# A change to a kernel

A Trainium2 kernel in raw Bass. Each change is traced through the code before it is run; then its result is given, and at the end why.

## The inputs

The reference program's inputs, by name, type and shape:

~~~text
L0_attn_x: float32 [16, 512, 128]
L0_attn_Wq: float32 [128, 128]
L0_attn_bq: float32 [128]
L0_attn_Wk: float32 [128, 128]
L0_attn_bk: float32 [128]
L0_attn_Wv: float32 [128, 128]
L0_attn_bv: float32 [128]
L0_attn_Wo: float32 [128, 128]
L0_attn_bo: float32 [128]
L0_attn_orf: float32 [32, 8]
L0_ffn_gate_W: float32 [128, 8]
L0_ffn_gate_b: float32 [8]
L0_ffn_W1: float32 [8, 128, 512]
L0_ffn_b1: float32 [8, 512]
L0_ffn_W2: float32 [8, 512, 128]
L0_ffn_b2: float32 [8, 128]
L0_c: float32 [16, 128]
L0_wmod: float32 [128, 768]
~~~

## The kernel

This version passes the check below. Parts that the changes do not touch are left out, as marked.

~~~python
from contextlib import ExitStack
import numpy as np
import concourse.bass as bass
from concourse import mybir
F32 = mybir.dt.float32
BF16 = mybir.dt.bfloat16
F32R = mybir.dt.float32r
I32 = mybir.dt.int32
ACT = mybir.ActivationFunctionType
ALU = mybir.AluOpType
AX = mybir.AxisListType
B, L, D = 16, 512, 128
NH, DH, M = 16, 8, 32
E, DFF = 8, 512
P = 128
LT = L // P
NT = B * LT
NC = NH * M // P
CW = D // NC
FC = DFF // P
NBLK = NT + E - 1
U = 8
R4 = 4
TURNS = -(-NBLK // U)
REST = NBLK - (TURNS - 1) * U
KNOWN = B - 3
EARLY = (KNOWN * L - E * (P - 1) + P - 1) // P // U * U
PITCH = NT * P + P
PADROW = E * PITCH
H2, X2, GT, ID, PW = 0, D, 2 * D, 3 * D, 3 * D + 8
NOROW = 1 << 20
FEPS = 1e-6
LNEPS = 1e-5
GMIN = 0.25
WB1, WB2 = DFF, DFF + FC
WB = WB2 + D
KP = P + 2
ROWS = 4
GA, SB, CB, GB = range(ROWS)
W_K, W_Q, W_V, W_O = (i * P for i in range(4))
W_ORF = 4 * P
W_GATE = W_ORF + P
W_BIAS = W_GATE + CW
W_CT = W_BIAS + 3
W_END = W_CT + B
C_ID, C_MASK, C_TRI, C_NORM = 0, P, 2 * P, 3 * P
C_PREF = C_NORM + P
C_LIST = C_PREF + E
C_NUM = C_LIST + E
C_PAD = C_NUM + LT
C_P = C_PAD + 1
C_END = C_P + 1
R_BO, R_GB = 0, D
R_END = R_GB + E
class Batch:
    def __init__(self, i, r):
        self.i, self.r = i, r
        self.v, self.half, self.par = 2 * i + r, i + r // 2, r % 2
    def __add__(self, n):
        return Batch(self.i, self.r + n)
def over_batches(eng, batch):
    batch(Batch(0, 0), first=True)
    batch(Batch(0, 1), second=True)
    batch(Batch(0, 2))
    with eng.Fori(1, B // 2 - 2) as i:
        batch(Batch(i, 1))
        batch(Batch(i, 2))
    batch(Batch(B // 2 - 2, 1), ahead=False)
    batch(Batch(B // 2 - 2, 2), ahead=False)
    batch(Batch(B // 2 - 1, 1), ahead=False, last=True)
class Steps:
    def __init__(self, eng, sem, base):
        self.eng, self.sem, self.base, self.n = eng, sem, base, 0
    def mark(self, instruction):
        instruction.then_inc(self.sem, 1)
        self.n += 1
    def wait(self):
        self.eng.wait_ge(self.sem, self.base + self.n)
def build(nc, x, weights, consts, rows, wmod, firsts, w2, out):
    lists = nc.dram_tensor("experts_lists", [PADROW + P, PW], F32).ap()
    mods = nc.dram_tensor("modulation_rows", [B, ROWS * D], F32).ap()
    with ExitStack() as ctx:
        def sb(name, shape, dt=F32):
            return ctx.enter_context(nc.sbuf_tensor(name, shape, dt))
        def pb(name):
            return ctx.enter_context(nc.psum_tensor(name, [P, 512], F32))
        def sem(name):
            return ctx.enter_context(nc.semaphore(name))
        xall = sb("xall", [P, NT, D])
        modb = sb("modb", [P, B, ROWS, D])
        wsb = sb("wsb", [P, W_END])
        csb = sb("csb", [P, C_END])
        rsb = sb("rsb", [P, R_END])
        firsts_sb = sb("firsts_sb", [P, E * WB])
        w2sb = sb("w2sb", [P, E * DFF])
        feat_w = sb("feat_w", [P, P])
        bv_cols = sb("bv_cols", [P, D])
        ones32 = sb("ones32", [P, CW])
        mhalf = sb("mhalf", [P, 2 * LT])
        padding = sb("padding", [P, PW])
        qf = sb("qf", [P, NC, L])
        wmod_sb = qf[:, :, :].rearrange("p c l -> p (c l)")[:, 0:6 * D]
        silu = sb("silu", [P, 3, B])
        modrow = sb("modrow", [B, ROWS, D])
        gsign = sb("gsign", [B, 2, D])
        ca1 = sb("ca1", [P, B])
# ... lines 107 to 151 left out
        endblk = sb("endblk", [P, E])
        done = sb("done", [P, E + 1])
        jump = sb("jump", [P, E])
        tab = sb("tab", [P, 2])
        tmp = sb("tmp", [P, 2, E])
        blk_e = sb("blk_e", [P, NBLK], I32)
        blk_row = sb("blk_row", [P, NBLK], I32)
        xin = [sb(f"xin{u}", [P, PW]) for u in range(U)]
        xT = [sb(f"xT{u}", [P, P]) for u in range(2)]
        firsts_c = [shared[:, u * WB2:(u + 1) * WB2] for u in range(R4)]
        g = [qf[:, u, :] for u in range(R4)]
        kf_row = kf[:, :, :, :].rearrange("p t c k -> p (t c k)")
        yb = [kf_row[:, u * D:(u + 1) * D] for u in range(U)]
        F = [pb("ps_feat0"), pb("ps_feat1")]
        KV, G = pb("ps_kv"), pb("ps_den")
        H, I = pb("ps_out"), pb("ps_gate")
        PJ = [pb("ps_proj0"), pb("ps_proj1")]
        HID = [F[0], F[1], KV, G]
        XT = H
        Y = PJ
        QB = [F[0], F[1], PJ[0], PJ[1]]
        Q_ORDER = (2, 3, 0, 1)
        counts = [G[:, 0:E], I[:, 2 * P + LT * E:2 * P + LT * E + E]]
        TB = [G, I]
        ident = csb[:, C_ID:C_ID + P]
        mask = csb[:, C_MASK:C_MASK + P]
        norm_w = csb[:, C_NORM:C_NORM + P]
        s_w = sem("weights_in")
        s_c = sem("consts_in")
        s_r = sem("rows_in")
        s_wm = sem("wmod_in")
        s_w1 = sem("w1_in")
        s_w2 = sem("w2_in")
        s_x = [sem("x_in_even"), sem("x_in_odd")]
        s_mrow = sem("mod_rows_out")
        s_mb = sem("mod_rows_in")
        s_set = sem("setup_step")
        s_pset = sem("pool_setup")
        s_fw = sem("feature_weights")
        s_silue = sem("silu_exp")
        s_silu = sem("silu_ready")
        s_modp = sem("mod_products")
        s_modr = sem("mod_rows_ready")
        s_cols = sem("mod_columns_ready")
        s_pad = sem("padding_out")
        s_ln1 = sem("ln1_step")
        s_ln2 = sem("ln2_step")
        s_var1 = sem("var1_ready")
        s_var2 = sem("var2_ready")
        s_rstd1 = sem("rstd1_ready")
        s_shift1 = sem("shift1_ready")
        s_rstd2 = sem("rstd2_ready")
        s_xn1 = sem("xn1_ready")
        s_xn2 = sem("xn2_ready")
        s_t1 = sem("xn1_transposed")
        s_hT = sem("hT_ready")
        s_bv = sem("bv_columns_ready")
        s_bop = sem("bv_product")
        s_bo = sem("bo_row_ready")
        s_proj = sem("projections")
        s_kst = sem("k_parts")
        s_qst = sem("q_parts")
        s_v = sem("v_ready")
        s_feat = sem("feature_products")
        s_exp = sem("features_ready")
        s_kv = sem("kv_product")
        s_kvT = sem("kvT_ready")
        s_kvt = sem("kv_transposed")
        s_kvm = sem("kvm_ready")
        s_eps = sem("kveps_ready")
        s_den = sem("den_product")
        s_num = sem("num_product")
        s_denp = sem("den_ready")
# ... lines 225 to 232 left out
        s_h2 = sem("h2_ready")
        s_h2t = sem("h2_transposed")
        s_h2T = sem("h2T_ready")
        s_gb = [sem("gate_rows_even"), sem("gate_rows_odd")]
        s_lg = sem("gate_product")
        s_lgT = sem("gateT_ready")
        s_lgt = sem("gate_transposed")
        s_rt = sem("routing_step")
        s_oh = sem("onehot_ready")
        s_rank = sem("rank_products")
        s_seen = sem("seen_updated")
        s_slot = sem("slots_ready")
        s_scat = [sem("rows_scattered_even"), sem("rows_scattered_odd")]
        s_end = sem("table_step")
        s_cnt = sem("count_product")
        s_tab = sem("table_columns")
        s_tabT = sem("table_transposed")
        s_cnti = sem("counts_ready")
        s_blk = sem("block_table_ready")
        s_xin = [sem(f"block_in{u}") for u in range(U)]
        s_bt = sem("block_transposed")
        s_bT = sem("block_T_ready")
        s_fc = sem("firsts_copied")
        s_hid = sem("hidden_product")
        s_gelu = sem("hidden_ready")
        s_y = sem("result_product")
        s_yb = sem("result_ready")
        s_yst = sem("result_step")
        s_yout = [sem(f"result_out{u}") for u in range(U)]
        block = ctx.enter_context(nc.Block())
        def apart(eng):
            eng.wait_ge(s_w, 16)
        def snapped(eng, value):
            return value if isinstance(value, int) else eng.snap(value)
        @block.sync
        def _(sp):
            sp.dma_start(wsb[:], weights).then_inc(s_w, 16)
            sp.dma_start(wmod_sb, wmod).then_inc(s_wm, 16)
            sp.dma_start(csb[:], consts).then_inc(s_c, 16)
            xv = x.rearrange("b (p t) d -> b p t d", t=LT)
            def load_x(b, parity):
                sp.dma_start(xall[:, bass.ds(b * LT, LT), :], xv[bass.ds(b, 1), :, :, :])\
                    .then_inc(s_x[parity], 16)
            load_x(0, 0)
            load_x(1, 1)
            sp.dma_start(rsb[:], rows).then_inc(s_r, 16)
            sp.wait_ge(s_modr, 1)
            sp.dma_start(mods, modrow[:, :, :].rearrange("b r d -> b (r d)")).then_inc(s_mrow, 16)
            sp.wait_ge(s_mrow, 16)
            sp.dma_start(modb[:, :, :, :].rearrange("p b r d -> p (b r d)"),
                         mods.rearrange("b n -> (b n)").unsqueeze(0).to_broadcast([P, B * ROWS * D]))\
                .then_inc(s_mb, 16)
            with sp.Fori(1, B // 2) as i:
                for parity in range(2):
                    sp.wait_ge(s_x[parity], 16 * i)
                    load_x(2 * i + parity, parity)
            sp.dma_start(firsts_sb[:], firsts).then_inc(s_w1, 16)
            sp.dma_start(w2sb[:, :].rearrange("p (e c d) -> p e c d", e=E, c=FC),
                         w2.rearrange("e (c p) d -> p e c d", p=P)).then_inc(s_w2, 16)
            sp.wait_ge(s_pset, 5)
            sp.dma_start(lists[PADROW:PADROW + P, :], padding[:]).then_inc(s_pad, 16)
            def load_block(k, u):
                row = sp.value_load(blk_row[0:1, bass.ds(k, 1)], min_val=0, max_val=PADROW)
                sp.dma_start(xin[u][:], lists[bass.ds(row, P), :]).then_inc(s_xin[u], 16)
            def load_next(i, u):
                sp.wait_ge(s_yout[u], 16 * i + 16)
                load_block(i * U + (U + u), u)
            def load_turns(start, stop):
                with sp.Fori(start, stop) as i:
                    for u in range(U):
                        load_next(i, u)
            def gate_rows(i, parity):
                sp.dma_start(pay[parity][:, :, GT:GT + D],
                             modb[:, bass.ds(2 * i + parity, 1), GB, :].to_broadcast([P, LT, D]))\
                    .then_inc(s_gb[parity], 16)
            sp.wait_ge(s_mb, 16)
            for parity in range(2):
                gate_rows(0, parity)
            with sp.Fori(1, B // 2 - 1) as i:
                for parity in range(2):
                    sp.wait_ge(s_scat[parity], 16 * LT * i)
                    gate_rows(i, parity)
            sp.wait_ge(s_scat[0], 16 * LT * (B // 2 - 1))
            gate_rows(B // 2 - 1, 0)
            sp.wait_ge(s_scat[1], 16 * LT * (KNOWN // 2))
            sp.wait_ge(s_blk, 1)
            for u in range(U):
                load_block(u, u)
            sp.wait_ge(s_scat[1], 16 * LT * (B // 2 - 1))
            gate_rows(B // 2 - 1, 1)
            load_turns(0, 2)
            sp.wait_ge(s_cnti, 1)
            for e in range(E):
                load_next(2, e)
                count = sp.value_load(cnt_i[0:1, e:e + 1], min_val=0, max_val=NT * P)
                sp.dma_start(lists[bass.ds(count + e * PITCH, P), :], padding[:]).then_inc(s_pad, 16)
            load_turns(3, EARLY // U - 1)
            for n in range(2):
                sp.wait_ge(s_scat[n], 16 * LT * B // 2)
            sp.wait_ge(s_pad, 16 * (E + 1))
            sp.wait_ge(s_blk, 2)
            load_turns(EARLY // U - 1, TURNS - 2)
            for u in range(REST):
                load_next(TURNS - 2, u)
        @block.gpsimd
        def _(pool):
            g_ = nc.gpsimd
            g_.memset(mhalf[:], -0.5).then_inc(s_pset, 1)
            g_.memset(padding[:], 0.0).then_inc(s_pset, 1)
            for n in range(2):
                g_.memset(pay[n][:, :, ID:PW], 0.0).then_inc(s_pset, 1)
            def rstd1_of(n, lo=0, hi=2 * LT, b=None):
                if b is not None:
                    apart(pool)
                    pool.wait_ge(s_xn1, b.v)
                pool.wait_ge(s_var1, n)
                g_.tensor_tensor(rstd1[:, lo:hi], ve1[:, lo:hi], mhalf[:, lo:hi], ALU.pow).then_inc(s_rstd1, 1)
                apart(pool)
                pool.wait_ge(s_rstd1, n)
                g_.tensor_tensor(shift1[:, lo:hi], mv1[:, lo:hi, 0], rstd1[:, lo:hi], ALU.mult).then_inc(s_shift1, 1)
            def rstd2_of(b, rows_of=None):
                if rows_of is not None:
                    pool.wait_ge(s_gb[rows_of.par], 16 * rows_of.half + 16)
                    apart(pool)
                pool.wait_ge(s_var2, b.v + 1)
                g_.tensor_tensor(rstd2[:], ve2[:], mhalf[:, 0:LT], ALU.pow).then_inc(s_rstd2, 1)
            def gated(b, first=False):
                ga = modb[:, bass.ds(b.v, 1), GA, :]
                if not first:
                    apart(pool)
                    pool.wait_ge(s_xb, b.v)
                g_.tensor_tensor(bog[:], rsb[:, R_BO:R_BO + D], ga.squeeze(1), ALU.mult).then_inc(s_bog, 1)
                apart(pool)
                pool.wait_ge(s_bog, b.v + 1)
                pool.wait_ge(s_xn1, b.v + 1)
                xt = xall[:, bass.ds(b.v * LT, LT), :]
                g_.tensor_tensor(xt, xt, bog[:, :].unsqueeze(1).to_broadcast([P, LT, D]), ALU.add)\
                    .then_inc(s_xb, 1)
                if not first:
                    apart(pool)
                    pool.wait_ge(s_op, b.v)
                g_.tensor_tensor(wo[:], wsb[:, W_O:W_O + D], ga.squeeze(1), ALU.mult).then_inc(s_wo, 1)
            def experts_input(b):
                h2 = pay[b.par][:, :, H2:H2 + D]
                apart(pool)
                pool.wait_ge(s_xn2, b.v + 1)
                g_.tensor_tensor(h2, xn2[:], modb[:, bass.ds(b.v, 1), CB, :].to_broadcast([P, LT, D]), ALU.mult)\
                    .then_inc(s_h2m, 1)
                apart(pool)
                pool.wait_ge(s_h2m, b.v + 1)
                g_.tensor_tensor(h2, h2, modb[:, bass.ds(b.v, 1), SB, :].to_broadcast([P, LT, D]), ALU.add)\
                    .then_inc(s_h2, 1)
            def scatter(b, tiles=range(LT)):
                value = snapped(pool, b.v + 1)
                apart(pool)
                pool.wait_ge(s_slot, value)
                for t in tiles:
                    g_.indirect_dma_start(out=lists, in_=pay[b.par][:, t, :], in_offset=None,
                                          out_offset=bass.IndirectOffsetOnAxis(ap=slot[b.par][:, t:t + 1], axis=0))\
                        .then_inc(s_scat[b.par], 16)
            def batch(b, first=False, second=False, last=False, ahead=True):
                if first:
                    pool.wait_ge(s_bo, 1)
                    pool.wait_ge(s_mb, 16)
                gated(b, first)
                if ahead and b.par == 0:
                    rstd1_of(b.half + 3, b=b + 2)
                if not first:
                    rstd2_of(b + -1, rows_of=None if second else b + -2)
                    experts_input(b + -1)
                if not first and not second:
                    scatter(b + -2)
            rstd1_of(1, 0, LT)
            rstd1_of(2, LT, 2 * LT)
            over_batches(pool, batch)
            end = Batch(0, B)
            rows_out = out.rearrange("b l d -> (b l) d")
            last_row = pool.to_reg(B * L - 1)
            def store(k):
                u = k % U
                pool.wait_ge(s_yb, k + 1)
                token = xin[u][:, ID:ID + 1].bitcast(I32)
                g_.indirect_dma_start(out=rows_out, in_=yb[u], in_offset=None,
                                      out_offset=bass.IndirectOffsetOnAxis(ap=token, axis=0),
                                      bounds_check=last_row, oob_is_err=False).then_inc(s_yout[u], 16)
            pool.wait_ge(s_gb[0], 16 * (B // 2))
            between = {5: lambda: rstd2_of(end + -1, rows_of=end + -1), 6: lambda: experts_input(end + -1)}
            for t in range(LT):
                between[1 + t] = lambda t=t: scatter(end + -2, [t])
                between[U + 2 + t] = lambda t=t: scatter(end + -1, [t])
            for k in range(NBLK):
                store(k)
                if k in between:
                    between[k]()
            for u in range(U):
                pool.wait_ge(s_yout[u], 16 * (TURNS if u < REST else TURNS - 1))
        @block.scalar
        def _(act):
            a = nc.scalar
            act.wait_ge(s_w, 16)
            a.activation(silu[:, 0, :], wsb[:, W_CT:W_CT + B], ACT.Exp, scale=-1.0).then_inc(s_silue, 1)
            def normalise1(b):
                act.wait_ge(s_shift1, b.v + 1 if isinstance(b.v, int) and b.v < 2 else b.half + 2)
                if not (isinstance(b.v, int) and b.v == 0):
                    act.wait_ge(s_t1, b.v)
                for t in range(LT):
                    at = b.par * LT + t
                    ins = a.activation(xn1[:, t, :], xall[:, bass.ds(b.v * LT + t, 1), :].squeeze(1), ACT.Identity,
                                       bias=shift1[:, at:at + 1], scale=rstd1[:, at:at + 1])
                ins.then_inc(s_xn1, 1)
            def modulate(b):
                act.wait_ge(s_t1, b.v + 1)
                a.activation(hT[:], H[:], ACT.Identity, bias=sa[:, bass.ds(b.v, 1)], scale=ca1[:, bass.ds(b.v, 1)])\
                    .then_inc(s_hT, 1)
            def k_parts(b):
                act.wait_ge(s_proj, 3 * b.v + 1)
                bias = wsb[:, W_BIAS:W_BIAS + 1]
                a.activation(kvals, PJ[0][:, :], ACT.Identity, bias=bias).then_inc(s_kst, 1)
                a.activation(ksqs, PJ[0][:, :], ACT.Square, bias=bias).then_inc(s_kst, 1)
            def q_parts(b):
                act.wait_ge(s_proj, 3 * b.v + 2)
                bias = wsb[:, W_BIAS + 1:W_BIAS + 2]
                a.activation(qvals[:], PJ[1][:, :], ACT.Identity, bias=bias).then_inc(s_qst, 1)
                a.activation(qsqs[:], PJ[1][:, :], ACT.Square, bias=bias).then_inc(s_qst, 1)
            def v_values(b):
                act.wait_ge(s_proj, 3 * b.v + 3)
                a.activation(v_sb[:], H[:, :].rearrange("p (t d) -> p t d", t=LT), ACT.Copy).then_inc(s_v, 1)
            def k_feature(b, c):
                act.wait_ge(s_feat, 2 * NC * b.v + c + 1)
                a.activation(kf[:, :, c, 0:P], QB[c][:, :].rearrange("p (t m) -> p t m", t=LT), ACT.Exp)\
                    .then_inc(s_exp, 1)
            def q_feature(b, n):
                act.wait_ge(s_feat, 2 * NC * b.v + NC + n + 1)
                a.activation(qf[:, Q_ORDER[n], :], QB[Q_ORDER[n]][:, :], ACT.Exp).then_inc(s_exp, 1)
            def h2T_copy(b):
                act.wait_ge(s_h2t, b.v + 1)
                a.activation(h2T[:], I[:], ACT.Copy).then_inc(s_h2T, 1)
            def gateT(b):
                act.wait_ge(s_lg, b.v + 1)
                a.activation(lgT[:], I[:, 0:P], ACT.Copy).then_inc(s_lgT, 1)
            def batch(b, first=False, second=False, last=False, ahead=True):
# ... lines 474 to 477 left out
                k_feature(b, 3)
                if not first and not second:
                    h2T_copy(b + -2)
                q_feature(b, 0)
# ... lines 482 to 485 left out
                q_feature(b, 3)
                if not first and not second:
                    gateT(b + -2)
                if not last:
# ... lines 490 to 496 left out
                a.activation(den[:], G[:], ACT.Identity, bias=kveps[:, 1:2]).then_inc(s_denp, 1)
                if not (isinstance(b.v, int) and b.v + 2 >= B):
                    normalise1(b + 2)
            start = Batch(0, 0)
            normalise1(start)
            act.wait_ge(s_cols, 1)
# ... lines 503 to 506 left out
            over_batches(act, batch)
            end = Batch(0, B)
            def copy_xT(k, u):
                act.wait_ge(s_bt, k + 1)
                a.activation(xT[u % 2][:], XT[:, 0:P], ACT.Copy).then_inc(s_bT, 1)
            def turn(i, last=False, between={}):
                for u in range(REST if last else U):
                    if not (last and u == REST - 1):
                        copy_xT(i * U + (u + 1), u + 1)
                    act.wait_ge(s_hid, i * U + (u + 1))
                    for c in range(FC):
                        ins = a.activation(g[u % R4][:, c * P:(c + 1) * P], HID[u % R4][:, c * P:(c + 1) * P],
                                           ACT.Gelu, bias=firsts_c[u % R4][:, WB1 + c:WB1 + c + 1])
                    ins.then_inc(s_gelu, 1)
                    for step in between.get(u, []):
                        step()
# ... lines 523 to 526 left out
            turn(1, between={
                1: [lambda: h2T_copy(end + -1)],
                2: [lambda: gateT(end + -1)]})
            with act.Fori(2, TURNS - 1) as i:
                turn(i)
            turn(TURNS - 1, last=True)
        @block.vector
        def _(dve):
            v = nc.vector
            def moments(s, st, mv, ve, ready, half=0.5):
                v.tensor_tensor(mv[:, :, 0:2], st[:, :, 1:3], st[:, :, 4:6], ALU.add)
                s.mark(v.tensor_tensor(mv[:, :, 2], st[:, :, 1], st[:, :, 4], ALU.subtract))
                s.wait()
                v.tensor_scalar(mv[:, :, 0], mv[:, :, 0], half, None, ALU.mult)
                v.tensor_scalar(mv[:, :, 1], mv[:, :, 1], 1.0 / D, LNEPS, ALU.mult, ALU.add)
                s.mark(v.tensor_tensor(mv[:, :, 2], mv[:, :, 2], mv[:, :, 2], ALU.mult))
                s.wait()
                v.scalar_tensor_tensor(out=ve, in0=mv[:, :, 2], scalar=0.25, in1=mv[:, :, 1],
                                       op0=ALU.mult, op1=ALU.add).then_inc(ready, 1)
            def x_stats(b, slot):
                for t in range(LT):
                    ins = v.bn_stats(st1[:, slot * LT + t, :], ln_row(b, 0, t))
                return ins
            def first_moments(n, lo=0, hi=2 * LT, marked=None):
                s = Steps(dve, s_ln1, 3 * n)
                s.mark(marked)
                s.wait()
                if not (isinstance(n, int) and n < 2):
                    dve.wait_ge(s_shift1, n)
                moments(s, st1[:, lo:hi, :], mv1[:, lo:hi, :], ve1[:, lo:hi], s_var1, half=-0.5)
            def ln_row(b, which, t):
                if which:
                    return pay[b.par][:, t, X2:X2 + D]
                return xall[:, bass.ds(b.v * LT + t, 1), :].squeeze(1)
            def normalise2(b, first=False):
                dve.wait_ge(s_rstd2, b.v + 1)
                if not first:
                    dve.wait_ge(s_h2m, b.v)
                for t in range(LT):
                    ins = v.tensor_scalar(xn2[:, t, :], ln_row(b, 1, t), mv2[:, t, 0:1], rstd2[:, t:t + 1],
                                          ALU.subtract, ALU.mult)
                ins.then_inc(s_xn2, 1)
            v.memset(ones32[:], 1.0).then_inc(s_set, 1)
            v.memset(kf[:, :, :, P:KP], FEPS).then_inc(s_set, 1)
            v.memset(ones_bf[:], 1.0).then_inc(s_set, 1)
            v.memset(seen[:], 0.0).then_inc(s_set, 1)
            dve.wait_ge(s_silue, 1)
            v.tensor_scalar(silu[:, 1, :], silu[:, 0, :], 1.0, None, ALU.add).then_inc(s_set, 1)
            dve.wait_ge(s_set, 5)
            v.reciprocal(silu[:, 2, :], silu[:, 1, :]).then_inc(s_set, 1)
            dve.wait_ge(s_set, 6)
            v.tensor_tensor(silu[:, 0, :], silu[:, 2, :], wsb[:, W_CT:W_CT + B], ALU.mult).then_inc(s_silu, 1)
            dve.wait_ge(s_c, 16)
            v.tensor_copy(num[:], csb[:, C_NUM:C_NUM + LT]).then_inc(s_fw, 1)
            dve.wait_ge(s_pset, 4)
            v.tensor_copy(padding[:, ID:ID + 1].bitcast(I32), csb[:, C_PAD:C_PAD + 1]).then_inc(s_pset, 1)
            v.tensor_scalar(feat_w[:], wsb[:, W_ORF:W_ORF + P], float(DH ** -0.25), None, ALU.mult).then_inc(s_fw, 1)
            v.tensor_copy(tri[:], csb[:, C_TRI:C_TRI + P]).then_inc(s_fw, 1)
            dve.wait_ge(s_x[0], 16)
            first_moments(0, 0, LT, marked=x_stats(Batch(0, 0), 0))
            v.tensor_copy(bv_cols[:], wsb[:, W_BIAS + 2:W_BIAS + 3].to_broadcast([P, D])).then_inc(s_bv, 1)
            dve.wait_ge(s_modp, 1)
            v.tensor_copy(sa[:], F[0][:, 0:B])
            v.tensor_scalar(ca1[:], F[0][:, B:2 * B], 1.0, None, ALU.add).then_inc(s_cols, 1)
            v.tensor_copy(modrow[:, SB, :], G[0:B, 0:D])
            v.tensor_scalar(modrow[:, CB, :], G[0:B, D:2 * D], 1.0, None, ALU.add)
            gates = [(n, row, src[0:B, 2 * D:3 * D]) for n, (row, src) in enumerate(((GA, KV), (GB, G)))]
            for n, row, gate in gates:
                ins = v.tensor_scalar(gsign[:, n, :], gate, 0.0, 2.0, ALU.is_ge, ALU.mult)
            ins.then_inc(s_set, 1)
            dve.wait_ge(s_set, 7)
            v.tensor_scalar(gsign[:, :, :], gsign[:, :, :], -1.0, None, ALU.add).then_inc(s_set, 1)
            dve.wait_ge(s_set, 8)
            for n, row, gate in gates:
                ins = v.tensor_tensor(modrow[:, row, :], gate, gsign[:, n, :], ALU.mult)
            ins.then_inc(s_set, 1)
            dve.wait_ge(s_set, 9)
            for n, row, gate in gates:
                ins = v.scalar_tensor_tensor(out=modrow[:, row, :], in0=modrow[:, row, :], scalar=GMIN,
                                             in1=gsign[:, n, :], op0=ALU.max, op1=ALU.mult)
            ins.then_inc(s_modr, 1)
            def kv_values(b, first=False):
                dve.wait_ge(s_kv, b.v + 1)
                if not first:
                    dve.wait_ge(s_denp, b.v)
                v.scalar_tensor_tensor(out=kvT[:, 0:P], in0=KV[:, 0:P], scalar=KV[:, P:P + 1], in1=mask,
                                       op0=ALU.add, op1=ALU.mult, accum_out=kvsum[:, 0:1])
                v.scalar_tensor_tensor(out=kvT[:, P:2 * P], in0=KV[:, 256:256 + P], scalar=float(L * FEPS), in1=mask,
                                       op0=ALU.add, op1=ALU.mult, accum_out=kvsum[:, 1:2]).then_inc(s_kvT, 1)
                dve.wait_ge(s_kvT, b.v + 1)
                v.tensor_scalar(kveps[:], kvsum[:], FEPS, None, ALU.mult).then_inc(s_eps, 1)
            def attention(b):
                dve.wait_ge(s_denp, b.v + 1)
                v.reciprocal(rden[:], den[:]).then_inc(s_rden, 1)
                dve.wait_ge(s_rden, b.v + 1)
                dve.wait_ge(s_num, b.v + 1)
                v.scalar_tensor_tensor(out=oT[:], in0=KV[:], scalar=kveps[:, 0:1], in1=rden[:],
                                       op0=ALU.add, op1=ALU.mult).then_inc(s_oT, 1)
            def residual(b, bank=H):
                dve.wait_ge(s_op, b.v + 1)
                dve.wait_ge(s_xb, b.v + 1)
                if not (isinstance(b.half, int) and b.half == 0):
                    dve.wait_ge(s_scat[b.par], 16 * LT * b.half)
                v.tensor_tensor(pay[b.par][:, :, X2:X2 + D], bank[:, :].rearrange("p (t d) -> p t d", t=LT),
                                xall[:, bass.ds(b.v * LT, LT), :], ALU.add).then_inc(s_x2, 1)
            def second_stats(b):
                value = snapped(dve, b.v + 1)
                apart(dve)
                dve.wait_ge(s_x2, value)
                s = Steps(dve, s_ln2, 3 * b.v)
                for t in range(LT):
                    ins = v.bn_stats(st2[:, t, :], ln_row(b, 1, t))
                s.mark(ins)
                s.wait()
                moments(s, st2, mv2, ve2[:], s_var2)
            def experts(b):
                s = Steps(dve, s_rt, 8 * b.v)
                tb = lambda r: r.unsqueeze(1).to_broadcast([P, LT, E])
                eb = lambda r: r.unsqueeze(2).to_broadcast([P, LT, E])
                dve.wait_ge(s_lgt, b.v + 1)
                s.mark(v.tensor_tensor(lg[:], I[:, P:2 * P].rearrange("p (t c) -> p t c", t=LT)[:, :, 0:E],
# ... lines 648 to 652 left out
                s.wait()
                s.mark(v.tensor_tensor(eq[:], eq[:], tb(csb[:, C_PREF:C_PREF + E]), ALU.mult))
                s.wait()
                s.mark(v.tensor_reduce(out=top[:], in_=eq[:], op=ALU.max, axis=AX.X))
                s.wait()
                v.tensor_tensor(oh[:], eq[:], eb(top[:, :]), ALU.is_equal).then_inc(s_oh, 1)
            def slots(b):
# ... lines 660 to 662 left out
                s.mark(v.tensor_tensor(rk[:], I[:, 2 * P:2 * P + LT * E].rearrange("p (t e) -> p t e", t=LT),
                                       csb[:, C_LIST:C_LIST + E].unsqueeze(1).to_broadcast([P, LT, E]), ALU.add))
                s.wait()
                v.tensor_tensor(seen[:], seen[:], ohsum[:], ALU.add).then_inc(s_seen, 1)
                v.tensor_copy(pay[b.par][:, :, ID:ID + 1].bitcast(I32), num[:, :].unsqueeze(2))
                s.mark(v.tensor_tensor(rk[:], rk[:], oh[:], ALU.mult))
                s.wait()
                v.tensor_scalar(num[:], num[:], float(L), None, ALU.add)
                s.mark(v.tensor_reduce(out=slot_f[:], in_=rk[:], op=ALU.add, axis=AX.X))
                s.wait()
                v.tensor_copy(slot[b.par][:], slot_f[:]).then_inc(s_slot, 1)
            def early_counts():
                dve.wait_ge(s_cnt, 1)
                v.tensor_copy(cnt_b[:], counts[0]).then_inc(s_end, 1)
                steps[0] += 1
            def table(part):
                s = Steps(dve, s_end, steps[0])
                if part == 1:
                    dve.wait_ge(s_cnt, 2)
                    v.tensor_copy(cnt_i[:], counts[1]).then_inc(s_cnti, 1)
                    s.mark(v.tensor_scalar(nblk[:], counts[1], float(P - 1), None, ALU.add))
                    s.wait()
                    s.mark(v.tensor_copy(cnt_b[:], nblk[:]))
                s.wait()
                s.mark(v.tensor_scalar(cnt_b[:], cnt_b[:], P.bit_length() - 1, None, ALU.arith_shift_right))
                s.wait()
                s.mark(v.tensor_copy(nblk[:], cnt_b[:]))
# ... lines 690 to 695 left out
                v.scalar_tensor_tensor(out=jump[:], in0=nblk[:], scalar=-1.0, in1=done[:, 1:E + 1],
                                       op0=ALU.mult, op1=ALU.add)
                s.mark(v.tensor_tensor_scan(out=endblk[:], data0=ones32[:, 0:E], data1=nblk[:], initial=0.0,
                                            op0=ALU.mult, op1=ALU.add))
                s.wait()
                s.mark(v.tensor_tensor(jump[:], jump[:], done[:, 0:E], ALU.subtract))
                s.wait()
                s.mark(v.tensor_scalar(jump[:], jump[:], float(PITCH // P), None, ALU.add))
                s.wait()
                number = csb[:, C_P:C_P + 1]
                v.scalar_tensor_tensor(out=tmp[:, 0, :], in0=endblk[:], scalar=number, in1=ones32[:, 0:E],
                                       op0=ALU.is_le, op1=ALU.mult, accum_out=tab[:, 0:1])
                s.mark(v.scalar_tensor_tensor(out=tmp[:, 1, :], in0=endblk[:], scalar=number, in1=jump[:],
                                              op0=ALU.is_le, op1=ALU.mult, accum_out=tab[:, 1:2]))
                s.wait()
                v.tensor_scalar(tab[:, 0:1], tab[:, 0:1], float(E - 1), None, ALU.min)
                s.mark(v.tensor_scalar(tab[:, 1:2], tab[:, 1:2], number, done[:, 0:1], ALU.add, ALU.add))
                s.wait()
                v.tensor_scalar(tab[:, 1:2], tab[:, 1:2], float(P), float(PADROW), ALU.mult, ALU.min)\
                    .then_inc(s_tab, 1)
                if part == 0:
                    s.mark(v.tensor_scalar(endblk[:], endblk[:], float(EARLY), None, ALU.min))
                    dve.wait_ge(s_tab, 1)
                    s.wait()
# ... lines 720 to 723 left out
            def table_rows(part):
                at, n = (0, EARLY) if part == 0 else (EARLY, NBLK - EARLY)
                dve.wait_ge(s_tabT, part + 1)
                v.tensor_copy(blk_e[0:1, at:at + n], TB[part][0:1, 0:n])
                v.tensor_copy(blk_row[0:1, at:at + n], TB[part][0:1, P:P + n]).then_inc(s_blk, 1)
                dve.wait_ge(s_blk, part + 1)
            def expert_of(k):
                return dve.value_load(blk_e[0:1, bass.ds(k, 1)], min_val=0, max_val=E - 1)
            expert = {}
            def copy_firsts(k):
                if k >= R4:
                    dve.wait_ge(s_gelu, k - (R4 - 1))
                v.tensor_copy(firsts_c[k % R4], firsts_sb[:, bass.ds(expert[k] * WB, WB2)]).then_inc(s_fc, 1)
                if k + 1 < NBLK:
                    expert[k + 1] = expert_of(k + 1)
            steps = [0]
            def batch(b, first=False, second=False, last=False, ahead=True):
# ... lines 741 to 748 left out
                if ahead:
                    if first:
                        dve.wait_ge(s_x[0], 32)
                        x_stats(b + 2, 0)
                        dve.wait_ge(s_x[1], 32)
                    elif second:
                        dve.wait_ge(s_x[0], 16 * (B // 2))
                        dve.wait_ge(s_x[1], 16 * (B // 2))
                    if b.par == 0:
                        first_moments(b.half + 2, marked=x_stats(b + 3, 1))
                    else:
                        x_stats(b + 3, 0)
                kv_values(b, first)
                if not first and not second:
                    experts(b + -2)
                if not first:
                    normalise2(b + -1, first=second)
                if not first and not second:
                    slots(b + -2)
                if last:
# ... lines 769 to 772 left out
                attention(b)
            start, end = Batch(0, 0), Batch(0, B)
            dve.wait_ge(s_x[1], 16)
            first_moments(1, LT, 2 * LT, marked=x_stats(start + 1, 1))
            dve.wait_ge(s_r, 16)
            dve.wait_ge(s_bop, 1)
            v.tensor_tensor(rsb[:, R_BO:R_BO + D], F[1][:, 0:D], rsb[:, R_BO:R_BO + D], ALU.add).then_inc(s_bo, 1)
            over_batches(dve, batch)
            def result(k):
                u = k % U
                y, e = yb[u], expert.pop(k)
                dve.wait_ge(s_y, k + 1)
                if k >= U:
                    dve.wait_ge(s_yout[u], 16 * (k // U))
                v.tensor_tensor(y, Y[k % 2][:, 0:D], firsts_sb[:, bass.ds(e * WB + WB2, D)], ALU.add)\
                    .then_inc(s_yst, 1)
                dve.wait_ge(s_yst, 2 * k + 1)
                v.tensor_tensor(y, y, xin[u][:, GT:GT + D], ALU.mult).then_inc(s_yst, 1)
                dve.wait_ge(s_yst, 2 * k + 2)
                v.tensor_tensor(y, y, xin[u][:, X2:X2 + D], ALU.add).then_inc(s_yb, 1)
            def turn(i, last=False, between={}):
                for u in range(REST if last else U):
                    k = i * U + u
                    if k + 2 < NBLK:
                        copy_firsts(k + 2)
                    if k >= 2:
                        result(k - 2)
                    for step in between.get(u, []):
                        step()
# ... lines 802 to 818 left out
        def _(pe):
            mm, tr = nc.tensor.matmul, nc.tensor.transpose
            pe.wait_ge(s_silu, 1)
            pe.wait_ge(s_wm, 16)
            sc = silu[:, 0, :]
            mm(KV[0:B, 0:3 * D], sc, wmod_sb[:, 0:3 * D], start=True, stop=True)
            mm(G[0:B, 0:3 * D], sc, wmod_sb[:, 3 * D:6 * D], start=True, stop=True)
            mm(F[0][:, 0:B], wmod_sb[:, 0:D], sc, start=True, stop=True)
            mm(F[0][:, B:2 * B], wmod_sb[:, D:2 * D], sc, start=True, stop=True).then_inc(s_modp, 1)
            pe.wait_ge(s_bv, 1)
            mm(F[1][:, 0:D], bv_cols[:], wsb[:, W_O:W_O + D], start=True, stop=True).then_inc(s_bop, 1)
            def transpose_xn(b, first=False):
                pe.wait_ge(s_xn1, b.v + 1)
                if not first:
                    pe.wait_ge(s_x2, b.v - 1)
                elif b.v:
                    pe.wait_ge(s_v, b.v)
                for t in range(LT):
                    ins = tr(H[:, t * P:(t + 1) * P], xn1[:, t, :], ident)
                ins.then_inc(s_t1, 1)
            def project(b, i, first=False):
                pe.wait_ge(s_hT, b.v + 1)
                if not first:
                    pe.wait_ge(s_exp, 2 * NC * b.v - NC + 1 + i)
                mm(PJ[i][:, :], wsb[:, i * P:(i + 1) * P], hT[:], start=True, stop=True).then_inc(s_proj, 1)
            def v_project(b):
                for t in range(LT):
                    ins = mm(H[:, t * P:(t + 1) * P], hT[:, t * P:(t + 1) * P], wsb[:, W_V:W_V + D],
                             start=True, stop=True)
                ins.then_inc(s_proj, 1)
            def k_features(b, first=False):
# ... lines 850 to 855 left out
                for t in range(LT):
                    tokens = slice(t * P, (t + 1) * P)
                    for c in range(NC):
                        at = slice(c * CW, (c + 1) * CW)
                        mm(QB[c][:, tokens], kvals[at, tokens], feat_w[at, :], start=True, stop=False)
                    for c in range(NC):
                        at = slice(c * CW, (c + 1) * CW)
# ... lines 863 to 865 left out
            def q_features(b):
                pe.wait_ge(s_exp, 2 * NC * b.v + NC)
                for c in Q_ORDER:
                    at = slice(c * CW, (c + 1) * CW)
                    mm(QB[c][:, :], feat_w[at, :], qvals[at, :], start=True, stop=False)
                for c in Q_ORDER:
                    at = slice(c * CW, (c + 1) * CW)
                    mm(QB[c][:, :], norm_w[at, :], qsqs[at, :], start=False, stop=True).then_inc(s_feat, 1)
# ... lines 874 to 888 left out
            def kv_transpose(b):
                pe.wait_ge(s_kvT, b.v + 1)
                for n in range(2):
                    ins = tr(G[:, n * P:(n + 1) * P], kvT[:, n * P:(n + 1) * P], ident)
                ins.then_inc(s_kvt, 1)
            def attend(b):
                pe.wait_ge(s_exp, 2 * NC * (b.v + 1))
                pe.wait_ge(s_kvm, b.v + 1)
                for c in range(NC):
                    ins = mm(G[c * CW:(c + 1) * CW, :], kvm[:, P + c * CW:P + (c + 1) * CW], qf[:, c, :],
                             start=True, stop=True)
                ins.then_inc(s_den, 1)
                for c in range(NC):
                    ins = mm(KV[c * CW:(c + 1) * CW, :], kvm[:, c * CW:(c + 1) * CW], qf[:, c, :],
                             start=True, stop=True)
                ins.then_inc(s_num, 1)
            def out_project(b, last=False, bank=H):
                pe.wait_ge(s_oT, b.v + 1)
                pe.wait_ge(s_wo, b.v + 1)
                if last:
                    pe.wait_ge(s_slot, B - 1)
                else:
                    pe.wait_ge(s_v, b.v + 2)
                for t in range(LT):
                    ins = mm(bank[:, t * P:(t + 1) * P], oT[:, t * P:(t + 1) * P], wo[:], start=True, stop=True)
                ins.then_inc(s_op, 1)
            def transpose_h2(b, first=False):
                pe.wait_ge(s_h2, b.v + 1)
                if not first:
                    pe.wait_ge(s_slot, b.v)
                for t in range(LT):
                    ins = tr(I[:, t * P:(t + 1) * P], pay[b.par][:, t, H2:H2 + D], ident)
                ins.then_inc(s_h2t, 1)
            def gate(b):
                pe.wait_ge(s_h2T, b.v + 1)
                for t in range(LT):
                    ins = mm(I[t * CW:(t + 1) * CW, 0:P], wsb[:, W_GATE:W_GATE + CW], h2T[:, t * P:(t + 1) * P],
                             start=True, stop=True)
                ins.then_inc(s_lg, 1)
            def gate_transpose(b):
                pe.wait_ge(s_lgT, b.v + 1)
                tr(I[:, P:2 * P], lgT[:], ident).then_inc(s_lgt, 1)
            def rank(b, first=False):
                pe.wait_ge(s_oh, b.v + 1)
                if not first:
                    pe.wait_ge(s_seen, b.v)
                out_ = I[:, 2 * P:2 * P + LT * E].rearrange("p (t e) -> p t e", t=LT)
                mm(out_, tri[:], oh[:], start=True, stop=False)
                for t in range(1, LT):
                    mm(out_[:, t:LT, :], ones_bf[:], oh[:, 0:LT - t, :], start=False, stop=False)
                mm(out_, ones_bf[:], seen[:, :].unsqueeze(1).to_broadcast([P, LT, E]), start=False, stop=True)\
                    .then_inc(s_rank, 1)
            def count(part):
                pe.wait_ge(s_seen, B if part else KNOWN)
                if part == 0:
                    pe.wait_ge(s_denp, B - 1)
                mm(counts[part], ones_bf[:], seen[:], start=True, stop=True).then_inc(s_cnt, 1)
            def table_transpose(part):
                pe.wait_ge(s_tab, part + 1)
                for n in range(2):
                    ins = tr(TB[part][0:1, n * P:(n + 1) * P], tab[:, n:n + 1], ident)
                ins.then_inc(s_tabT, 1)
            def batch(b, first=False, second=False, last=False, ahead=True):
                third = isinstance(b.v, int) and b.v == 2
                if last:
                    count(0)
                k_features(b, first)
                v_project(b)
                if not first and not second:
                    transpose_h2(b + -2, first=third)
                if not first:
# ... lines 960 to 962 left out
                q_features(b)
                if not first and not second:
                    gate(b + -2)
                if not last:
                    transpose_xn(b + 1, first)
                kv_product(b, first)
                if not last:
                    project(b + 1, 0)
                if not first and not second:
                    gate_transpose(b + -2)
                kv_transpose(b)
                if not last:
                    project(b + 1, 1)
                if not first and not second:
                    rank(b + -2, first=third)
                attend(b)
            pe.wait_ge(s_fw, 3)
            pe.wait_ge(s_set, 4)
            start, end = Batch(0, 0), Batch(0, B)
            transpose_xn(start, first=True)
            for i in range(2):
# ... lines 984 to 988 left out
            def transpose_block(k, u, loads):
                pe.wait_ge(s_xin[u % U], 16 * loads)
                tr(XT[:, 0:P], xin[u % U][:, H2:H2 + D], ident).then_inc(s_bt, 1)
            def hidden(k, u):
                pe.wait_ge(s_fc, k + 1)
                pe.wait_ge(s_bT, k + 1)
                for c in range(FC):
                    ins = mm(HID[u % R4][:, c * P:(c + 1) * P], firsts_c[u % R4][:, c * P:(c + 1) * P], xT[u % 2][:],
                             start=True, stop=True)
                ins.then_inc(s_hid, 1)
            def expert_of(k):
                return pe.value_load(blk_e[0:1, bass.ds(k, 1)], min_val=0, max_val=E - 1)
            def second(k, u, e, early=False):
                pe.wait_ge(s_gelu, k + 1)
                if not early:
                    pe.wait_ge(s_yst, 2 * k - 3)
                for c in range(FC):
                    ins = mm(Y[u % 2][:, 0:D], g[u % R4][:, c * P:(c + 1) * P], w2sb[:, bass.ds(e * DFF + c * D, D)],
                             start=(c == 0), stop=(c == FC - 1))
                ins.then_inc(s_y, 1)
            def turn(i, first=False, last=False, between={}):
                for u in range(REST if last else U):
                    k = i * U + u
                    if k - 2 == EARLY:
                        pe.wait_ge(s_blk, 2)
                    if not (first and u < 2):
                        e = expert_of(k - 2)
                    if first and u == 2:
                        pe.wait_ge(s_oT, B)
                    hidden(k, u)
                    if not (last and u == REST - 1):
                        transpose_block(k + 1, u + 1, i + 1 + (u + 1) // U)
                    if not (first and u < 2):
                        second(k - 2, (u - 2) % U, e, early=first and u < 4)
                    for step in between.get(u, []):
                        step()
# ... lines 1025 to 1043 left out
def program(nc, ins, outs):
    build(nc, *ins, *outs)
_OUT = (B, L, D)
def _constants():
    c = np.zeros((P, C_END), np.float32)
    p = np.arange(P)
    c[:, C_ID:C_ID + P] = np.eye(P)
    c[:, C_MASK:C_MASK + P] = (p[:, None] % CW) // DH == p[None, :] // M
    c[:, C_TRI:C_TRI + P] = p[:, None] < p[None, :]
    for r in range(P):
# ... lines 1054 to 1061 left out
def kernel(L0_attn_x, L0_attn_Wq, L0_attn_bq, L0_attn_Wk, L0_attn_bk, L0_attn_Wv, L0_attn_bv, L0_attn_Wo,
# ... lines 1063 to 1089 left out
    aps = [nc.dram_tensor(n, v.shape, mybir.dt.from_np(v.dtype), kind="ExternalInput").ap()
           for n, v in arrays.items()]
    out = nc.dram_tensor("out", _OUT, F32, kind="ExternalOutput").ap()
# ... lines 1093 to 1096 left out
~~~

## The check

Each version is built for the chip and then run in the instruction-level simulator with its race detector on. The run must end, and the outputs must be finite and agree with the reference within bounds. A version can fail by a data race, a semaphore race, a deadlock, NaN or inf, wrong values, a read of memory that it has not written, or a refusal by the build. The simulator fills memory that was never written with NaN and refuses most reads of bytes that still belong to an earlier tile.

## Change 1, to the kernel above

~~~diff
--- before.py
+++ after.py
@@ -23,6 +23,7 @@
 R4 = 4
 TURNS = -(-NBLK // U)
 REST = NBLK - (TURNS - 1) * U
+EARLY_ROWS = 4
 KNOWN = B - 3
 EARLY = (KNOWN * L - E * (P - 1) + P - 1) // P // U * U
 PITCH = NT * P + P
@@ -185,6 +186,7 @@
         s_x = [sem("x_in_even"), sem("x_in_odd")]
         s_mrow = sem("mod_rows_out")
         s_mb = sem("mod_rows_in")
+        s_mbl = sem("late_mod_rows_in")
         s_set = sem("setup_step")
         s_pset = sem("pool_setup")
         s_fw = sem("feature_weights")
@@ -266,26 +268,32 @@
             return value if isinstance(value, int) else eng.snap(value)
         @block.sync
         def _(sp):
-            sp.dma_start(wsb[:], weights).then_inc(s_w, 16)
-            sp.dma_start(wmod_sb, wmod).then_inc(s_wm, 16)
-            sp.dma_start(csb[:], consts).then_inc(s_c, 16)
             xv = x.rearrange("b (p t) d -> b p t d", t=LT)
             def load_x(b, parity):
                 sp.dma_start(xall[:, bass.ds(b * LT, LT), :], xv[bass.ds(b, 1), :, :, :])\
                     .then_inc(s_x[parity], 16)
+            sp.dma_start(wsb[:], weights).then_inc(s_w, 16)
             load_x(0, 0)
+            sp.dma_start(wmod_sb, wmod).then_inc(s_wm, 16)
+            sp.dma_start(csb[:], consts).then_inc(s_c, 16)
             load_x(1, 1)
             sp.dma_start(rsb[:], rows).then_inc(s_r, 16)
+            for b in range(2, EARLY_ROWS):
+                sp.wait_ge(s_x[b % 2], 16 * (b // 2))
+                load_x(b, b % 2)
+            def load_rows(lo, hi, landed):
+                sp.dma_start(modb[:, lo:hi, :, :].rearrange("p b r d -> p (b r d)"),
+                             mods[lo:hi, :].rearrange("b n -> (b n)").unsqueeze(0)
+                             .to_broadcast([P, (hi - lo) * ROWS * D])).then_inc(landed, 16)
             sp.wait_ge(s_modr, 1)
             sp.dma_start(mods, modrow[:, :, :].rearrange("b r d -> b (r d)")).then_inc(s_mrow, 16)
             sp.wait_ge(s_mrow, 16)
-            sp.dma_start(modb[:, :, :, :].rearrange("p b r d -> p (b r d)"),
-                         mods.rearrange("b n -> (b n)").unsqueeze(0).to_broadcast([P, B * ROWS * D]))\
-                .then_inc(s_mb, 16)
-            with sp.Fori(1, B // 2) as i:
+            load_rows(0, EARLY_ROWS, s_mb)
+            with sp.Fori(EARLY_ROWS // 2, B // 2) as i:
                 for parity in range(2):
                     sp.wait_ge(s_x[parity], 16 * i)
                     load_x(2 * i + parity, parity)
+            load_rows(EARLY_ROWS, B, s_mbl)
             sp.dma_start(firsts_sb[:], firsts).then_inc(s_w1, 16)
             sp.dma_start(w2sb[:, :].rearrange("p (e c d) -> p e c d", e=E, c=FC),
                          w2.rearrange("e (c p) d -> p e c d", p=P)).then_inc(s_w2, 16)
@@ -308,6 +316,7 @@
             sp.wait_ge(s_mb, 16)
             for parity in range(2):
                 gate_rows(0, parity)
+            sp.wait_ge(s_mbl, 16)
             with sp.Fori(1, B // 2 - 1) as i:
                 for parity in range(2):
                     sp.wait_ge(s_scat[parity], 16 * LT * i)
@@ -394,6 +403,8 @@
                 if first:
                     pool.wait_ge(s_bo, 1)
                     pool.wait_ge(s_mb, 16)
+                if isinstance(b.v, int) and b.v == 2:
+                    pool.wait_ge(s_mbl, 16)
                 gated(b, first)
                 if ahead and b.par == 0:
                     rstd1_of(b.half + 3, b=b + 2)
@@ -576,15 +587,15 @@
             v.reciprocal(silu[:, 2, :], silu[:, 1, :]).then_inc(s_set, 1)
             dve.wait_ge(s_set, 6)
             v.tensor_tensor(silu[:, 0, :], silu[:, 2, :], wsb[:, W_CT:W_CT + B], ALU.mult).then_inc(s_silu, 1)
+            dve.wait_ge(s_x[0], 16)
+            first_moments(0, 0, LT, marked=x_stats(Batch(0, 0), 0))
+            v.tensor_copy(bv_cols[:], wsb[:, W_BIAS + 2:W_BIAS + 3].to_broadcast([P, D])).then_inc(s_bv, 1)
+            v.tensor_scalar(feat_w[:], wsb[:, W_ORF:W_ORF + P], float(DH ** -0.25), None, ALU.mult).then_inc(s_fw, 1)
             dve.wait_ge(s_c, 16)
             v.tensor_copy(num[:], csb[:, C_NUM:C_NUM + LT]).then_inc(s_fw, 1)
             dve.wait_ge(s_pset, 4)
             v.tensor_copy(padding[:, ID:ID + 1].bitcast(I32), csb[:, C_PAD:C_PAD + 1]).then_inc(s_pset, 1)
-            v.tensor_scalar(feat_w[:], wsb[:, W_ORF:W_ORF + P], float(DH ** -0.25), None, ALU.mult).then_inc(s_fw, 1)
             v.tensor_copy(tri[:], csb[:, C_TRI:C_TRI + P]).then_inc(s_fw, 1)
-            dve.wait_ge(s_x[0], 16)
-            first_moments(0, 0, LT, marked=x_stats(Batch(0, 0), 0))
-            v.tensor_copy(bv_cols[:], wsb[:, W_BIAS + 2:W_BIAS + 3].to_broadcast([P, D])).then_inc(s_bv, 1)
             dve.wait_ge(s_modp, 1)
             v.tensor_copy(sa[:], F[0][:, 0:B])
             v.tensor_scalar(ca1[:], F[0][:, B:2 * B], 1.0, None, ALU.add).then_inc(s_cols, 1)
~~~

### Trace

1. The hunks, in order.
 - A constant `EARLY_ROWS = 4`.
 - A new semaphore `s_mbl`.
 - The sync queue: `load_x(0, 0)` moves ahead of `wmod` and `consts`; batches 2 and 3 of `xall` are loaded before the wait on `s_modr`; the `modb` broadcast is split at row 4, the parts counted on `s_mb` and `s_mbl`; the x loop starts at 2.
 - The sync queue: a wait on `s_mbl` before the `gate_rows` loop.
 - The pool: a wait on `s_mbl` in the batch with `b.v == 2`.
 - The vector setup: `first_moments(0, ...)`, `bv_cols` and `feat_w` move ahead of the wait on `s_c`; `num`, the padding row and `tri` follow.

2. Constant and semaphore. L=512 and P=128 give LT=4, and B=16. The printed semaphores number about 90, counting two per parity list and eight per `U` list; lines 225 to 232 are left out and hold at most eight more. One extra stays far below the 256 the Trainium skill gives per core. No new SBUF or PSUM is taken, so no space sum is needed.

3. x loads by count. Each parity has its own semaphore.
 - Loads 0 and 1 bring `s_x[0]` and `s_x[1]` to 16.
 - b=2: `sp.wait_ge(s_x[b % 2], 16 * (b // 2))` waits for 16 on parity 0, then loads 2. b=3 does the same on parity 1. Both go to 32.
 - Loop i=2: waits for 32, loads 4 and 5. Middle, i=5: waits for 80, loads 10 and 11. Last, i=7: waits for 112, loads 14 and 15; totals 128.
 Every batch is loaded exactly once. `dve.wait_ge(s_x[0], 16 * (B // 2))` asks for 128, which is reached.

4. Can a partial increment of a later load satisfy a wait meant for an earlier one? The Trainium skill's DMA page warns of exactly this for two transfers in flight on one semaphore. The issuing engine waits for the full count before the next load of that parity, so at most one is in flight per semaphore. `dve.wait_ge(s_x[0], 16)` can be met only by load 0, and `dve.wait_ge(s_x[0], 32)` only once load 2 has landed. Closed.

5. Does the earlier load of batches 2 and 3 overwrite bytes in use? `xall[:, bass.ds(b * LT, LT), :]` puts batch 2 in tiles 8 to 11 and batch 3 in 12 to 15. Readers before that work on batches 0 and 1, tiles 0 to 7. `gated` writes only its own batch. First readers of batches 2 and 3 are `x_stats(b + 2, 0)` after the 32 on `s_x[0]`, and `x_stats(b + 3, 1)` with b=0 after the 32 on `s_x[1]`. The scalar engine's `normalise1(b + 2)` waits on `s_shift1`, which descends from those statistics through `s_var1` and the pool. Disjoint and ordered.

6. The split of `mods`. The whole write of `mods` is counted by `s_mrow`, and `sp.wait_ge(s_mrow, 16)` stands before both `load_rows` calls, so both DRAM reads see landed data. One row is ROWS*D = 512 elements. The first call covers rows 0 to 3, 2048 elements; the second rows 4 to 15, 6144 elements, 24 KiB per partition. In both operands rows b are adjacent, so the grouping `(b r d)` merges to one contiguous run and the shapes agree: [128, 2048] and [128, 6144]. Together they cover 0 to 15 with no overlap. A broadcast source may repeat; the destination names each element once. Closed.

7. Who reads `modb` before its part has landed? Pool, `b.v`=0: `gated(0)` reads row 0 after `s_mb` 16. `b.v`=1: row 1, and `experts_input(0)` row 0. `b.v`=2: the new wait comes before `gated`. Does `Batch(0, 2)` satisfy `isinstance(b.v, int)`? `over_batches` calls it outside the loop with integers 0 and 2, so `2 * i + r` = 2 and the wait is emitted. Rows 2 and 3 were in the first part anyway; row 4 is first touched later in program order, inside the loop at i=1, r=2. Row 15, in `experts_input(end + -1)`, is later still.

8. Sync reads. `gate_rows(0, 0)` and `gate_rows(0, 1)` read rows 0 and 1 after `s_mb` 16. Loop i=1 reads rows 2 and 3, i=2 rows 4 and 5, the tail 14 and 15, all after `sp.wait_ge(s_mbl, 16)`. Each of the two semaphores gets one transfer only, so 16 means all of it has landed.

9. Could the new waits close a cycle? The second `load_rows` depends on `s_modr`, `s_mrow` and the x loads only, and it is issued before any wait on `s_scat` or `s_pset`. The early x waits depend on sync's own transfers. The pool at batch 2 waits for a transfer that needs nothing from the pool's batches. `s_modr` comes from the vector engine after `s_modp`, from the PE after `s_silu` and `s_wm`; `wmod` is issued before the early waits. No cycle.

10. Vector reorder: do the moved reads have their sources? `bv_cols` and `feat_w` read `wsb`. The vector engine waits on `s_silue`, raised by an activation issued after `act.wait_ge(s_w, 16)`, and the `silu` product already reads `wsb` under that order. `x_stats` of batch 0 follows `s_x[0]` 16. `first_moments(0, ...)` touches `st1`, `mv1`, `ve1`, none of them from `csb` or the pool. The steps inside it carry their own `s_ln1` waits, from base 0.

11. `num`, padding and `tri` read `csb` after `dve.wait_ge(s_c, 16)`. `s_fw` now rises for `feat_w`, `num`, `tri`; the PE's `pe.wait_ge(s_fw, 3)` needs all three, and `tri` still implies `s_c`. That covers the PE's `ident` and `norm_w`. Could 2 of 3 mislead another waiter? No printed wait on `s_fw` uses a smaller value. The padding copy still waits for `s_pset` 4 and makes it 5, which sync awaits.

12. Same-engine neighbours. The Trainium skill warns that back-to-back vector instructions do not order a read after a write. The new adjacencies are: `silu` product then `bn_stats` (different buffers), `bv_cols` then `feat_w` then `num`, and the padding copy then `tri` (all different destinations). `tri` is followed by `sa`, which reads PSUM `F[0]` after `s_modp`. Nothing depends across them. All their operands start at partition 0.

13. Left-out lines of `batch`, `slots` and `kernel` could hold further readers of `modb`; none printed does without a wait. No fault was found. The riskiest access is the pool's and sync's read of `modb` rows from 4 on, closed by `pool.wait_ge(s_mbl, 16)` and `sp.wait_ge(s_mbl, 16)`. The forecast is that the version passes.

Verdict before the run: it passes the check (chance of passing: 92 in 100).

### Result

The version failed with a data race.

~~~text
RaceCondition: Single-core race (core 0)
READ(mhalf) without proper synchronization with prior op WRITE(mhalf) which is Pool instruction #5, but this READ is only synchronized with Pool instructions through #4.
Prior Instruction I-1114 :  PL Memset out=[dt.float32@mhalf_set:[[8, 128], [1, 8]]] mode=Const constant=3204448256  update:S[pool_setup]++1
Current Instruction I-1119 :  PL TensorTensor wait:S[var1_ready]>=1 out=[dt.float32@rstd1_set:[[8, 128], [1, 4]]] in=[dt.float32@ve1_set:[[8, 128], [1, 4]], dt.float32@mhalf_set:[[8, 128], [1, 4]]] op=AluOpType.pow  update:S[rstd1_ready]++1
~~~

## Trying a fix

The message names the pool's first memset, `mhalf`, as Pool instruction #5, and a `pow` reading `mhalf` after `var1_ready` >= 1 that is synchronised only through #4. That is `rstd1_of(1, 0, LT)`, whose sole wait is `pool.wait_ge(s_var1, n)`. Before the change, `first_moments(0, ...)` stood behind `dve.wait_ge(s_pset, 4)`, so `s_var1` carried the four memsets' completion back to the pool. Moving it ahead of that wait cut this path; program order does not replace it. A repair must order the memset before the first `pow`. One wait on the pool does so and leaves the vector order free. Count 4 takes in every pool increment; the fifth follows the vector engine's own wait for 4. Later `pow` reads in `rstd1_of` and `rstd2_of` follow in the queue.

~~~diff
--- before.py
+++ after.py
@@ -414,4 +414,5 @@
                 if not first and not second:
                     scatter(b + -2)
+            pool.wait_ge(s_pset, 4)
             rstd1_of(1, 0, LT)
             rstd1_of(2, LT, 2 * LT)
~~~

The pool then starts its first `pow` only after all four memsets have completed. These depend on nothing, so no cycle arises, and the vector engine's later increment to 5 is ordered after the four counted ones. No semaphore or space is added. The other readers of `csb` and `padding` keep `s_fw` 3 and `s_pset` 5. The remaining risk is a second lost ordering in left-out lines. Chance of passing: 90 in 100.

The patched version passed the check.

The run confirms that the wait cures the fault for the check; it was not run on a chip. It keeps the whole change and gives up only the overlap of the first `pow` with the pool's memsets. The cause calls `pool.wait_ge(s_var1, n)` the sole wait of `rstd1_of(1, 0, LT)`; that holds for its `pow`, while its product also has `apart(pool)` and `pool.wait_ge(s_rstd1, n)`. The fix also names only `s_fw` 3 and `s_pset` 5 for the other readers of `csb` and `padding`; the vector engine's own reads of `csb` rest on its `dve.wait_ge(s_c, 16)`. A count below 4 was not tried.

## Why change 1 failed

The check takes no order from the pool's program order: a Pool read of what an earlier Pool instruction wrote needs a wait on a counted completion or an explicit drain. Before the change the order ran through the vector engine, whose `dve.wait_ge(s_pset, 4)` stood ahead of the increment of `s_var1`.

The chip is probably unharmed (not run). Both operands start at partition 0, so each Q7 core reads partitions it wrote. The Trainium skill's GPSIMD page reports the stale-read hazard for partitions a different core wrote, and says a core finishes its share before starting the next instruction.

On a chip. Only the checker objects to this; by the code and the pages no harm to the result on a chip follows (not run).

The trace in hindsight. Step 10 stops short. It says `first_moments(0, ...)` touches nothing "from `csb` or the pool". That checks what the moved block reads and writes, but not what its completion signal promised to others. The step did not follow `s_var1` to its consumer, `rstd1_of`.

Step 11 noted that the padding copy "still waits for `s_pset` 4" without seeing that `first_moments` now precedes that wait. Step 12 looked only at vector neighbours.

The printed code was enough: `mhalf` has one writer, counted on `s_pset`, and the pool's printed code had no wait on `s_pset` anywhere.

Step 13's forecast of a pass, and its ranking of the `modb` rows as the riskiest access, were therefore wrong. The `modb`, `xall` and deadlock steps, 3 to 9, agree with the code and with the pass of the patched version.

To carry over. When a block that increments a semaphore is moved ahead of a wait on its engine, list every consumer of that semaphore and check whether it relied on the passed wait, including for data its own engine wrote earlier.
